# A change to a kernel

A Trainium2 kernel in raw Bass. Each change is traced through the code before it is run; then its result is given, and at the end why.

## The inputs

From the reference program:

~~~python
kernel_name = 'mk_flamingo_gated_d1_seqx_r4_2a80f2'
~~~

The reference program's inputs, by name, type and shape:

~~~text
x: float32 [4, 512, 512]
itok_BxS_13_99985: int32 [4, 512]
ctx_2048: float32 [4, 512, 512]
g_xattn: float32 [1]
g_ffn: float32 [1]
L0_ffn_gate_w: float32 [2048, 512]
L0_ffn_gate_b: float32 [2048]
L0_ffn_val_w: float32 [2048, 512]
L0_ffn_val_b: float32 [2048]
L0_ffn_out_w: float32 [512, 2048]
L0_ffn_out_b: float32 [512]
~~~

## The kernel

This version passes the check below. Parts that the changes do not touch are left out, as marked.

~~~python
import concourse.bass as bass
from concourse import mybir
from contextlib import ExitStack
def gated_block(nc, x, token_ids, ctx_w, g_xattn, g_ffn, gate_w, gate_b, val_w, val_b, out_w, out_b, out):
    f32, f16, bf16 = mybir.dt.float32, mybir.dt.float16, mybir.dt.bfloat16
    i32, u32 = mybir.dt.int32, mybir.dt.uint32
    ALU, ACT, AX = mybir.AluOpType, mybir.ActivationFunctionType, mybir.AxisListType
    P = 128
    B, S, D = x.shape
    N = B * S
    E = ctx_w.shape[0]
    H = gate_w.shape[0]
    KD = D // P
    TILES = N // P
    UNITS = TILES + E - 1
    COLS = N // P
    PER_EXPERT = 25000 // E
    HC = H // D
    G = H // P
    EPS = 1e-5
# ... lines 21 to 30 stand in the diff
    tok_v = token_ids.rearrange("b (q c) -> (b q) c", c=COLS)
    x1_rows = nc.dram_tensor("x1_rows", (N, ROW), f32, kind="Internal").ap()
    ctx = ExitStack()
    with ctx:
        def sb(name, shape, dt):
            return ctx.enter_context(nc.sbuf_tensor(name, shape, dt))
        def sem(name):
            return ctx.enter_context(nc.semaphore(name))
        raw = sb("raw", [P, 3 * G, D], f32)
        raw_flat = raw[:, :, :].rearrange("p g d -> p (g d)")
        tern = sb("tern", [P, 3 * G, D], bf16)
        w_hi = sb("w_hi", [P, E * KD, D], f16)
        w_lo = sb("w_lo", [P, E * KD, D], f16)
        xg = sb("xg", [P, XG, D], f32)
        h_sb = sb("h_sb", [P, D], f32)
        silu_sb = sb("silu_sb", [P, D], f32)
        gu_sb = sb("gu_sb", [P, D], f32)
        turned = sb("turned", [P, 4, D], f16)
        hT_hi, hT_lo, guT_hi, guT_lo = (turned[:, i, :] for i in range(4))
        x1_sb = sb("x1_sb", [P, 2, ROW], f32)
        sign_sb = sb("sign_sb", [P, 2, 2 * D], bf16)
        ident32 = sb("ident32", [P, P], f32)
        ident16 = sb("ident16", [P, P], bf16)
        ones32 = sb("ones32", [P, P], f32)
        ones16 = sb("ones16", [P, P], bf16)
# ... lines 56 to 62 stand in the diff
        mean_var = sb("mean_var", [P, 2], f32)
        rstd = sb("rstd", [P, 1], f32)
        bn6 = sb("bn6", [P, 2, 6], f32)
        halves = sb("halves", [P, 2], f32)
        magic = sb("magic", [P, 2], f32)
# ... lines 68 to 74 stand in the diff
        gam_sum = sb("gam_sum", [P, 3], f32)
        var_eps = sb("var_eps", [P, 2], f32)
        one = sb("one", [P, 1], f32)
# ... lines 78 to 106 stand in the diff
            at[0] += n
            return v if dt == f32 else v.bitcast(dt)
        bias_g, bias_v, bias_o = area(H), area(H), area(D)
        g_pre = area(2 * D).rearrange("p (b d) -> p b d", b=2)
        s_post = area(2 * D).rearrange("p (b d) -> p b d", b=2)
        v_pre = area(2 * D).rearrange("p (b d) -> p b d", b=2)
        x1_in = area(XG * ROW).rearrange("p (b d) -> p b d", b=XG)
        z = area(2 * H).rearrange("p (b d) -> p b d", b=2)
        xn = area(D)
        assert at[0] <= G * D * 2
# ... lines 117 to 122 left out
        y_out = area(2 * D).rearrange("p (b d) -> p b d", b=2)
        sc = area(16 * TILES).rearrange("p (t k) -> p t k", k=16)
        assert at[0] <= 3 * G * D
        bank = [ctx.enter_context(nc.psum_tensor(f"bank{i}", [P, D], f32)) for i in range(8)]
        hT_ps, a_ps, guT_ps, y_ps = bank[0:4]
# ... lines 128 to 135 stand in the diff
        o_ps = bank[7]
        tok_loaded, gates_loaded = sem("tok_loaded"), sem("gates_loaded")
        ctx_loaded = [sem(f"ctx_loaded{e}") for e in range(E)]
# ... lines 139 to 145 stand in the diff
        scattered = [sem(f"scattered{n}") for n in range(2)]
        rstd_made = sem("rstd_made")
        unit_bn, unit_aggr, x1_bn, x1_stats, eps_added, x1_ready = (
            sem("unit_bn"), sem("unit_aggr"), sem("x1_bn"), sem("x1_stats"), sem("eps_added"), sem("x1_ready"))
        h_made, hT_done, hThi_made, hTlo_made = sem("h_made"), sem("hT_done"), sem("hThi_made"), sem("hTlo_made")
        a_done, silu_made, gu_made = sem("a_done"), sem("silu_made"), sem("gu_made")
        guT_done, guThi_made, guTlo_made = sem("guT_done"), sem("guThi_made"), sem("guTlo_made")
        y_done, x1_made = sem("y_done"), sem("x1_made")
        abs_summed, gam_done, gam_step, gam_made = sem("abs_summed"), sem("gam_done"), sem("gam_step"), sem("gam_made")
        rounded, signed, wT_done, wT_kept = sem("rounded"), sem("signed"), sem("wT_done"), sem("wT_kept")
        bias_loaded = sem("bias_loaded")
        x1_loaded = [sem(f"x1_loaded{n}") for n in range(XG)]
        xn_made, x_step, xs_made, xq_made, xi_made, xiT_done, xiT_kept = (
            sem("xn_made"), sem("x_step"), sem("xs_made"), sem("xq_made"), sem("xi_made"), sem("xiT_done"), sem("xiT_kept"))
        g_done, v_done, g_made, v_made, s_made, z_made = (
            sem("g_done"), sem("v_done"), sem("g_made"), sem("v_made"), sem("s_made"), sem("z_made"))
        zmax_made, z_step, zs_made, zq_made, zi_made, ziT_done, ziT_kept = (
            sem("zmax_made"), sem("z_step"), sem("zs_made"), *([sem(f"{name}{half}") for half in range(2)] for name in (
                "zq_made", "zi_made", "ziT_done", "ziT_kept")))
        xs2_made, zs2_made, outgam_made = sem("xs2_made"), sem("zs2_made"), sem("outgam_made")
        o_done, o_made, biased, stored = sem("o_done"), sem("o_made"), sem("biased"), [sem("stored0"), sem("stored1")]
        block = ctx.enter_context(nc.Block())
        def flat(ap):
            return ap.rearrange("p a b -> p (a b)")
        @block.sync
        def _(sp):
            sp.dma_start(tok[:, :], tok_v).then_inc(tok_loaded, 16)
# ... lines 173 to 186 stand in the diff
            sp.dma_start(bias_o, out_b.partition_broadcast(P)).then_inc(bias_loaded, 16)
            for n in range(2):
                sp.wait_ge(scattered[n], 16 * ((UNITS + 1 - n) // 2))
            for t in range(XG):
                sp.dma_start(x1_in[:, t, :], x1_rows[t * P:(t + 1) * P, :]).then_inc(x1_loaded[t], 16)
            with sp.Fori(0, TILES // XG - 1) as r:
                for n in range(XG):
                    t = r * XG + n
                    sp.wait_ge(o_made, t + 1)
                    sp.dma_start(out_rows[bass.ds(t * P, P), :], y_out[:, n % 2, :]).then_inc(stored[n % 2], 16)
                    sp.dma_start(x1_in[:, n, :], x1_rows[bass.ds(t * P + XG * P, P), :]).then_inc(x1_loaded[n], 16)
            for t in range(TILES - XG, TILES):
                sp.wait_ge(o_made, t + 1)
                sp.dma_start(out_rows[t * P:(t + 1) * P, :], y_out[:, t % 2, :]).then_inc(stored[t % 2], 16)
            for n in range(2):
# ... lines 202 to 209 stand in the diff
            pool.wait_ge(consts_made, 1)
            nc.gpsimd.affine_select(out=before16[:, :], in_=before16[:, :], compare_op=ALU.is_gt, fill=0.0,
                                    base=0, pattern=[[1, P]], channel_multiplier=-1).then_inc(consts16, 1)
            nc.gpsimd.memset(ident32[:, :], 0.0).then_inc(consts_made, 1)
# ... lines 214 to 228 stand in the diff
                nc.gpsimd.indirect_dma_start(
# ... lines 230 to 235 stand in the diff
                    in_=x1_sb[:, j % 2, :], in_offset=None, bounds_check=N - 1, oob_is_err=False,
                ).then_inc(scattered[j % 2], 16)
            eps_adds = [0]
            def rstd_of(var, to, kind, stats, n, made):
                pool.wait_ge(stats, n + 1)
# ... lines 241 to 243 left out
                nc.gpsimd.tensor_tensor(eps, var, halves[:, 1:2], ALU.add).then_inc(eps_added, 1)
                eps_adds[0] += 1
                pool.wait_ge(eps_added, eps_adds[0])
                nc.gpsimd.tensor_tensor(to, eps, halves[:, 0:1], ALU.pow).then_inc(made, 1)
# ... lines 248 to 252 left out
            def round_pair(p):
                m = p // (G // 2)
                if p % (G // 2) == 0:
                    pool.wait_ge(gam_made, m + 1)
                    for q in range(4):
# ... lines 258 to 266 stand in the diff
            for j in range(UNITS + 2):
                if j + 2 < UNITS:
                    unit_rstd(j + 2)
# ... lines 270 to 276 stand in the diff
                    round_pair(2 * (j + 1 - W_SLOT) + 1)
            def zi_free(u):
# ... lines 279 to 285 stand in the diff
                                        ALU.add, ALU.mult).then_inc(zi_made[half], 1)
            def z_chunk(t, c):
                pool.wait_ge(s_made, HC * t + c + 1)
                pool.wait_ge(v_made, HC * t + c + 1)
                nc.gpsimd.tensor_tensor(flat(z[:, bass.ds(t % 2, 1), c * D:(c + 1) * D]), s_post[:, c % 2, :],
                                        v_pre[:, c % 2, :], ALU.mult).then_inc(z_made, 1)
            def add_bias(t):
                pool.wait_ge(xn_made, t + 1)
                v = flat(x1_in[:, bass.ds(t % XG, 1), 0:D])
                nc.gpsimd.tensor_tensor(v, v, bias_o, ALU.add).then_inc(biased, 1)
            pool.wait_ge(z_step, 1)
            def slot(t, before=True, before2=True, after=True, unit=True):
                if unit:
                    z_chunk(t, 0)
                if after:
                    add_bias(t + 1)
                if unit:
                    z_chunk(t, 1)
                if before2:
                    zi_free(t - 1)
                if unit:
                    z_chunk(t, 2)
                if before:
                    unshift_z(t, 0)
                if unit:
                    z_chunk(t, 3)
                if before:
                    unshift_z(t, 1)
# ... lines 314 to 318 left out
            slot(TILES - 1, after=False)
            slot(TILES, after=False, unit=False)
        @block.tensor
        def _(pe):
            pe.wait_ge(consts16, 3)
            pe.wait_ge(mask_made, 1)
            mask_flat = flat(mask[:, :, :])
            nc.tensor.matmul(prefix_ps, before16[:, :], mask_flat, start=True, stop=False)
            for s in range(1, COLS + 1):
                last = nc.tensor.matmul(prefix_ps[:, s * E:], ones16[:, :], mask_flat[:, 0:(COLS + 1 - s) * E],
                                        start=False, stop=(s == COLS))
            last.then_inc(prefix_done, 1)
            def ctx_group(n):
                e, kd = n // KD, n % KD
                if n == 0:
# ... lines 334 to 363 stand in the diff
            def turn_gu(j):
                pe.wait_ge(gu_made, j + 1)
                for k in range(KD):
                    last = nc.tensor.transpose(guT_ps[:, k * P:(k + 1) * P], gu_sb[:, k * P:(k + 1) * P], ident32[:, :])
                last.then_inc(guT_done, 1)
            def turn_pair(p, b, first=False):
                pe.wait_ge(signed, p + 1)
                if not first:
                    pe.wait_ge(wT_kept, p - 1)
                for i in range(2):
                    for k in range(KD):
# ... lines 375 to 386 stand in the diff
                    for b in range(2):
                        turn_pair(2 * (j - W_SLOT - 1) + b, b, first_pairs)
                if before:
                    pe.wait_ge(guTlo_made, j)
# ... lines 391 to 411 stand in the diff
            for b in range(2):
                turn_pair(PAIRS - 2 + b, b)
            def turn_x(t):
                pe.wait_ge(xi_made, t + 1)
                for k in range(KD):
                    last = nc.tensor.transpose(xiT_ps[:, k * P:(k + 1) * P], xi[:, k * P:(k + 1) * P], ident16[:, :])
                last.then_inc(xiT_done, 1)
            def gate_val(t, c, start=False):
                n = HC * t + c
                for m, (ps, made, done) in enumerate(((g_ps, g_made, g_done), (v_ps, v_made, v_done))):
                    if not (start and c < 2):
                        pe.wait_ge(made, n - 1)
                    for k in range(KD):
                        rhs = tern[:, m * G + c * KD:m * G + (c + 1) * KD, k * P:(k + 1) * P]
                        last = nc.tensor.matmul(ps[c % 2][:, :].rearrange("p (a b) -> p a b", b=P),
                                                flat(xiT[:, bass.ds(t % 2, 1), k * P:(k + 1) * P]), rhs, start=(k == 0), stop=(k == KD - 1))
                    last.then_inc(done, 1)
            def turn_z(t, half):
                pe.wait_ge(zi_made[half], t + 1)
                for k in range(G // 2):
                    c = half * H // 2 + k * P
                    last = nc.tensor.transpose(ziT_ps[half][:, k * P:(k + 1) * P], zi[:, c:c + P], ident16[:, :])
                last.then_inc(ziT_done[half], 1)
            def down(t, half, start=False):
# ... lines 436 to 438 left out
                for k in range(half * G // 2, (half + 1) * G // 2):
                    last = nc.tensor.matmul(o_ps[:, :], ziT[:, k, :], tern[:, 2 * G + k, :],
                                            start=(k == 0), stop=(k == G - 1))
                if half == 1:
                    last.then_inc(o_done, 1)
            def ffn_slot(t, unit=True, before=True, after=True, start=False, start_down=False):
# ... lines 445 to 456 left out
                if before:
                    down(t - 2, 1)
                if after:
                    turn_x(t + 1)
                if unit:
                    gate_val(t, 3)
            pe.wait_ge(wT_kept, PAIRS)
            turn_x(0)
            ffn_slot(0, before=False, start=True)
            ffn_slot(1, before=False)
            ffn_slot(2, start_down=True)
            with pe.Fori(3, TILES - 1) as t:
                ffn_slot(t)
            ffn_slot(TILES - 1, after=False)
            for t in (TILES, TILES + 1):
# ... lines 472 to 484 stand in the diff
            def silu(j):
                act.wait_ge(a_done, j + 1)
                nc.scalar.activation(silu_sb[:, :], a_ps[:, :], ACT.Silu, scale=1 / (H_SCALE * W_SCALE)).then_inc(silu_made, 1)
# ... lines 488 to 511 stand in the diff
                if unit:
                    silu(j)
                if after:
                    h_hi(j + 1)
# ... lines 516 to 528 stand in the diff
            def x_round(t):
                act.wait_ge(xs_made, t + 1)
                nc.scalar.activation(xq, xn, ACT.Identity, scale=flat(sc[:, bass.ds(t, 1), 2:3]),
                                     bias=magic[:, 0:1]).then_inc(xq_made, 1)
            def x_unshift(t, start=False):
# ... lines 534 to 536 left out
                nc.scalar.activation(xi, xq, ACT.Identity, bias=magic[:, 1:2]).then_inc(xi_made, 1)
            def x_keep(t):
                act.wait_ge(xiT_done, t + 1)
                nc.scalar.activation(flat(xiT[:, bass.ds(t % 2, 1), :]), xiT_ps, ACT.Copy).then_inc(xiT_kept, 1)
            def z_round(t, half, start=False):
# ... lines 542 to 545 left out
                nc.scalar.activation(zq[:, a:b], flat(z[:, bass.ds(t % 2, 1), a:b]), ACT.Identity,
                                     scale=flat(sc[:, bass.ds(t, 1), 12:13]), bias=magic[:, 0:1]).then_inc(zq_made[half], 1)
            def silu_gate(t, c, start=False):
# ... lines 549 to 552 left out
                nc.scalar.activation(s_post[:, c % 2, :], g_pre[:, c % 2, :], ACT.Silu).then_inc(s_made, 1)
            def z_keep(t, half):
                act.wait_ge(ziT_done[half], t + 1)
                nc.scalar.activation(flat(ziT[:, half * G // 2:(half + 1) * G // 2, :]), ziT_ps[half], ACT.Copy).then_inc(ziT_kept[half], 1)
# ... lines 557 to 583 left out
            with act.Fori(2, TILES - 1) as t:
                ffn_slot(t)
            ffn_slot(TILES - 1, after=False)
            ffn_slot(TILES, unit=False, after=False)
            ffn_slot(TILES + 1, unit=False, before=False, after=False)
        @block.vector
        def _(dve):
            steps = [0]
            def then(ins):
                steps[0] += 1
                ins.then_inc(route_step, 1)
                dve.wait_ge(route_step, steps[0])
            v = nc.vector
# ... lines 597 to 647 stand in the diff
            def norm(j):
                dve.wait_ge(rstd_made, j + 1)
                v.tensor_scalar(h_sb[:, :], unit_rows(j), mean_var[:, 0:1], rstd[:, 0:1],
                                ALU.subtract, ALU.mult).then_inc(h_made, 1)
            def unit_stats(j):
                dve.wait_ge(gathered[j % XG], j // XG * 16 + 16)
# ... lines 654 to 658 left out
            def h_low(j):
                dve.wait_ge(hThi_made, j + 1)
                v.scalar_tensor_tensor(hT_lo, hT_ps[:, :], H_SCALE, hT_hi, ALU.mult, ALU.subtract).then_inc(hTlo_made, 1)
            def gu(j):
                dve.wait_ge(silu_made, j + 1)
                v.scalar_tensor_tensor(gu_sb[:, :], a_ps[:, :], 1 / (H_SCALE * W_SCALE), silu_sb[:, :],
                                       ALU.mult, ALU.mult).then_inc(gu_made, 1)
            def gu_low(j):
                dve.wait_ge(guThi_made, j + 1)
                v.scalar_tensor_tensor(guT_lo, guT_ps[:, :], GU_SCALE, guT_hi, ALU.mult, ALU.subtract).then_inc(guTlo_made, 1)
            def x1(j):
# ... lines 670 to 672 left out
                v.scalar_tensor_tensor(x1_sb[:, j % 2, 0:D], y_ps[:, :], y_scale[:, 0:1], xg[:, j % XG, :],
                                       ALU.mult, ALU.add).then_inc(x1_made, 1)
                dve.wait_ge(x1_made, j + 1)
                v.bn_stats(bn6[:, 1, :], x1_sb[:, j % 2, 0:D]).then_inc(x1_bn, 1)
            def x1_aggr(j):
                dve.wait_ge(x1_bn, j + 1)
                v.bn_aggr(x1_sb[:, j % 2, MEAN:ROW], bn6[:, 1, :]).then_inc(x1_stats, 1)
            def keep_pair(p, b):
                dve.wait_ge(wT_done, p + 1)
# ... lines 682 to 706 stand in the diff
                if j >= 2:
                    x1_aggr(j - 2)
                if j < UNITS:
                    gu(j)
                if j + 1 < UNITS:
                    h_low(j + 1)
                if j + 2 < UNITS:
                    unit_stats(j + 2)
                if 0 <= j - W_SLOT - 1 < PAIRS // 2:
                    for b in range(2):
                        keep_pair(2 * (j - W_SLOT - 1) + b, b)
                if j + 2 < UNITS:
# ... lines 719 to 726 stand in the diff
            def col(t, k, w=1):
                return flat(sc[:, bass.ds(t, 1), k:k + w])
            def tile_rows(t):
                return flat(x1_in[:, bass.ds(t % XG, 1), 0:D])
            def tile_norm(t, start=False):
                if not start:
                    dve.wait_ge(xq_made, t)
                of = bass.ds(t % XG, 1)
                v.tensor_scalar(xn, tile_rows(t), flat(x1_in[:, of, MEAN:MEAN + 1]), flat(x1_in[:, of, RSTD:RSTD + 1]),
                                ALU.subtract, ALU.mult).then_inc(xn_made, 1)
            def x_max(t):
                dve.wait_ge(xn_made, t + 1)
                v.tensor_reduce(col(t, 0), xn, AX.X, ALU.max, apply_absolute_value=True).then_inc(x_step, 1)
            def x_gamma(t):
                dve.wait_ge(x_step, 2 * t + 1)
                v.tensor_scalar(col(t, 1), col(t, 0), 1e-5, 1 / QMAX, ALU.max, ALU.mult).then_inc(x_step, 1)
            def x_scales(t):
                dve.wait_ge(x_step, 2 * t + 2)
                v.reciprocal(col(t, 2), col(t, 1)).then_inc(xs_made, 1)
                v.tensor_scalar(col(t, 3, 2), gam[:, 0:2], col(t, 1), None, ALU.mult).then_inc(xs2_made, 1)
            def pre_gate(t, c, start=False):
# ... lines 748 to 753 left out
                v.scalar_tensor_tensor(g_pre[:, c % 2, :], g_ps[c % 2][:, :], col(t, 3), bias_g[:, c * D:(c + 1) * D],
                                       ALU.mult, ALU.add).then_inc(g_made, 1)
            def pre_val(t, c, start=False):
# ... lines 757 to 760 left out
                v.scalar_tensor_tensor(v_pre[:, c % 2, :], v_ps[c % 2][:, :], col(t, 4), bias_v[:, c * D:(c + 1) * D],
                                       ALU.mult, ALU.add).then_inc(v_made, 1)
# ... lines 763 to 766 left out
            def z_max_all(t):
                dve.wait_ge(zmax_made, HC * t + HC)
                v.tensor_reduce(col(t, 9), col(t, 5, 4), AX.X, ALU.max).then_inc(z_step, 1)
            def z_gamma(t):
                dve.wait_ge(z_step, 2 * t + 2)
                v.tensor_scalar(col(t, 11), col(t, 9), 1e-5, 1 / QMAX, ALU.max, ALU.mult).then_inc(z_step, 1)
# ... lines 773 to 856 left out
~~~

## The check

Each version is built for the chip and then run in the instruction-level simulator with its race detector on. The run must end, and the outputs must be finite and agree with the reference within bounds. A version can fail by a data race, a semaphore race, a deadlock, NaN or inf, wrong values, a read of memory that it has not written, or a refusal by the build. The simulator fills memory that was never written with NaN and refuses most reads of bytes that still belong to an earlier tile.

## Change 1, to the kernel above

~~~diff
--- before.py
+++ after.py
@@ -21,10 +21,12 @@
     MAGIC = 12582912.0
     H_SCALE, W_SCALE, GU_SCALE = 64.0, 256.0, 4.0
     QMAX = 127.0
+    CEIL = MAGIC * P
     OFF = 2 * N
     XG = 4
     MEAN, RSTD, ROW = D, D + 1, D + 2
     W_SLOT = 8
+    GAMMA_SLOT = (4, 8, 12)
     PAIRS = 3 * G // 2
     x_rows = x.rearrange("b s d -> (b s) d")
     out_rows = out.rearrange("b s d -> (b s) d")
@@ -56,7 +58,6 @@
         before16 = sb("before16", [P, P], bf16)
         mask = sb("mask", [P, COLS + 1, E], bf16)
         tok = sb("tok", [P, COLS], i32)
-        perm_sb = sb("perm_sb", [P, 3 * UNITS], f32)
         gather_at = sb("gather_at", [P, UNITS], u32)
         scatter_at = sb("scatter_at", [P, UNITS], u32)
         expert_row = sb("expert_row", [1, UNITS], i32)
@@ -68,7 +69,7 @@
         gates = sb("gates", [P, 2], f32)
         tanh_g = sb("tanh_g", [P, 2], f32)
         y_scale = sb("y_scale", [P, 1], f32)
-        abs_sum = sb("abs_sum", [P, 12], f32)
+        abs_sum = sb("abs_sum", [P, PAIRS], f32)
         gam = sb("gam", [P, 3], f32)
         inv_gam = sb("inv_gam", [P, 3], f32)
         out_gam = sb("out_gam", [P, 1], f32)
@@ -78,29 +79,23 @@
         route = h_sb[:, :]
         ge = route[:, 0:3 * COLS].rearrange("p (k c) -> p k c", k=3)
         tokf = route[:, 48:64]
-        tiles_of = route[:, 64:68]
-        tiles_raw = route[:, 68:72]
-        tile_base = route[:, 72:76]
-        base = route[:, 76:80]
+        ceiled = route[:, 64:68]
+        raised = route[:, 68:72]
+        base = route[:, 72:76]
         place = route[:, 80:144].rearrange("p (c e) -> p c e", e=E)
         place_m = route[:, 144:208].rearrange("p (c e) -> p c e", e=E)
         slot_f = route[:, 208:224]
         unit_a = route[:, 224:240]
         unit_f = route[:, 240:256]
         row_f = route[:, 256:272]
-        inv = route[:, 272:272 + UNITS]
-        inv2 = route[:, 300:300 + UNITS]
-        scat_f = route[:, 330:330 + UNITS]
-        perm_f = route[:, 360:360 + UNITS]
+        absent = route[:, 272:272 + UNITS]
         exp_f = route[:, 390:390 + 3 * UNITS].rearrange("p (k u) -> p k u", k=3)
         iotas = gu_sb[:, :]
-        iota_col = iotas[:, 0:P]
-        iota_row = iotas[:, P:P + 1]
-        iota_off = iotas[:, P + 1:P + 2]
-        iota_c = iotas[:, 160:160 + COLS]
-        row_hot = turned[:, :, :].rearrange("p a b -> p (a b)").bitcast(bf16).rearrange("p (c r) -> p c r", r=P)
-        unit_hot = silu_sb[:, :].bitcast(bf16)[:, 0:COLS * 3 * UNITS].rearrange(
-            "p (c k u) -> p c k u", c=COLS, k=3)
+        iota_unit = iotas[:, 0:UNITS]
+        iota_id = iotas[:, 32:32 + COLS]
+        iota_col = iotas[:, 64:128].bitcast(f16)
+        row_hot = turned[:, :, :].rearrange("p a b -> p (a b)").rearrange("p (c r) -> p c r", r=P)
+        unit_hot = silu_sb[:, 0:COLS * UNITS].bitcast(f16).rearrange("p (k c u) -> p k c u", k=2, c=COLS)
         at = [0]
         def area(n, dt=f32):
             v = raw_flat[:, at[0]:at[0] + n]
@@ -128,8 +123,9 @@
         wT_ps = [bank[4][:, :].bitcast(bf16), bank[5][:, :].bitcast(bf16)]
         small = bank[6]
         prefix_ps = small[:, 0:(COLS + 1) * E]
-        perm_ps = small[:, 128:128 + 3 * UNITS]
+        perm_ps = small[:, 128:128 + UNITS]
         gam_ps = bank[7]
+        ctx_bank = [bank[n] for n in (1, 2, 3, 4, 5, 7)]
         g_ps, v_ps = bank[0:2], bank[2:4]
         ziT_ps = wT_ps
         xiT_ps = bank[6][:, :].bitcast(bf16)[:, 0:D]
@@ -139,7 +135,9 @@
         raw_loaded = [sem(f"raw_loaded{n}") for n in range(12)]
         consts_made, consts32, consts16 = sem("consts_made"), sem("consts32"), sem("consts16")
         mask_made, prefix_done, hot_made, perm_done = sem("mask_made"), sem("prefix_done"), sem("hot_made"), sem("perm_done")
-        route_step, indices_made = sem("route_step"), sem("indices_made")
+        route_step, gather_ready, scatter_ready, experts_ready = (
+            sem("route_step"), sem("gather_ready"), sem("scatter_ready"), sem("experts_ready"))
+        unit_hot_made, silu_first = sem("unit_hot_made"), sem("silu_first")
         ctxT_done, whi_made, wlo_made = sem("ctxT_done"), sem("whi_made"), sem("wlo_made")
         tanh_made, yscale_made = sem("tanh_made"), sem("yscale_made")
         gathered = [sem(f"gathered{n}") for n in range(XG)]
@@ -173,14 +171,23 @@
             for e in range(E):
                 sp.dma_start(raw[:, 2 * G + KD * e:2 * G + KD * (e + 1), :],
                              ctx_w[e, :, :].rearrange("(c p) d -> p c d", p=P)).then_inc(ctx_loaded[e], 16)
-            for n, w in enumerate((gate_w, val_w)):
-                for q in range(4):
+            sp.dma_start(gates[:, 0:1], g_xattn.partition_broadcast(P)).then_inc(gates_loaded, 16)
+            sp.dma_start(gates[:, 1:2], g_ffn.partition_broadcast(P)).then_inc(gates_loaded, 16)
+            for q in range(XG):
+                sp.wait_ge(gathered[q], 16)
+            for n in range(12):
+                if n >= XG:
+                    sp.wait_ge(gathered[n % XG], 16 * (n // XG + 1))
+                m, q = n // 4, n % 4
+                if m < 2:
+                    w = (gate_w, val_w)[m]
                     rows = w[q * 4 * P:(q + 1) * 4 * P, :].rearrange("(g p) d -> p g d", p=P)
-                    sp.dma_start(raw[:, n * G + 4 * q:n * G + 4 * q + 4, :], rows).then_inc(raw_loaded[4 * n + q], 16)
-            sp.wait_ge(ctxT_done, E * KD)
-            for q in range(4):
-                cols = out_w[q * P:(q + 1) * P, :].rearrange("p (g m) -> p g m", m=P)
-                sp.dma_start(raw[:, 2 * G:3 * G, q * P:(q + 1) * P], cols).then_inc(raw_loaded[8 + q], 16)
+                    sp.dma_start(raw[:, m * G + 4 * q:m * G + 4 * q + 4, :], rows).then_inc(raw_loaded[n], 16)
+                else:
+                    if q == 0:
+                        sp.wait_ge(ctxT_done, E * KD)
+                    cols = out_w[q * P:(q + 1) * P, :].rearrange("p (g m) -> p g m", m=P)
+                    sp.dma_start(raw[:, 2 * G:3 * G, q * P:(q + 1) * P], cols).then_inc(raw_loaded[n], 16)
             sp.wait_ge(signed, G)
             sp.dma_start(bias_g, gate_b.partition_broadcast(P)).then_inc(bias_loaded, 16)
             sp.dma_start(bias_v, val_b.partition_broadcast(P)).then_inc(bias_loaded, 16)
@@ -202,8 +209,7 @@
                 sp.wait_ge(stored[n], 16 * TILES // 2)
         @block.gpsimd
         def _(pool):
-            nc.gpsimd.dma_start(gates[:, 0:1], g_xattn.partition_broadcast(P)).then_inc(gates_loaded, 16)
-            nc.gpsimd.dma_start(gates[:, 1:2], g_ffn.partition_broadcast(P)).then_inc(gates_loaded, 16)
+            nc.gpsimd.memset(one[:, :], 1.0).then_inc(consts32, 1)
             nc.gpsimd.memset(mask[:, COLS, :], 0.0).then_inc(consts16, 1)
             nc.gpsimd.memset(ones16[:, :], 1.0).then_inc(consts16, 1)
             nc.gpsimd.memset(before16[:, :], 1.0).then_inc(consts_made, 1)
@@ -214,15 +220,15 @@
             pool.wait_ge(consts_made, 2)
             nc.gpsimd.affine_select(out=ident32[:, :], in_=ident32[:, :], compare_op=ALU.not_equal, fill=1.0,
                                     base=0, pattern=[[-1, P]], channel_multiplier=1).then_inc(consts_made, 1)
+            for ap, pattern, first, step in ((iota_unit, [[P, UNITS]], 0, 0), (iota_id, [[1, COLS]], 1, COLS),
+                                             (iota_col, [[1, P]], 0, 0)):
+                nc.gpsimd.iota(ap, pattern=pattern, base=first, channel_multiplier=step,
+                               allow_small_or_imprecise_dtypes=True).then_inc(consts32, 1)
+            for ap, value in ((halves[:, 0:1], -0.5), (halves[:, 1:2], EPS),
+                              (magic[:, 0:1], MAGIC), (magic[:, 1:2], -MAGIC), (ones32[:, :], 1.0)):
+                nc.gpsimd.memset(ap, value).then_inc(consts32, 1)
             pool.wait_ge(consts_made, 3)
             nc.gpsimd.tensor_copy(ident16[:, :], ident32[:, :]).then_inc(consts16, 1)
-            for ap, pattern, first, step in ((iota_col, [[1, P]], 0, 0), (iota_row, [[0, 1]], 0, 1),
-                                             (iota_off, [[0, 1]], OFF, 1), (iota_c, [[1, COLS]], 0, 0)):
-                nc.gpsimd.iota(ap, pattern=pattern, base=first, channel_multiplier=step,
-                               allow_small_or_imprecise_dtypes=True).then_inc(consts32, 1)
-            for ap, value in ((ones32[:, :], 1.0), (halves[:, 0:1], -0.5), (halves[:, 1:2], EPS),
-                              (magic[:, 0:1], MAGIC), (magic[:, 1:2], -MAGIC), (one[:, :], 1.0)):
-                nc.gpsimd.memset(ap, value).then_inc(consts32, 1)
             def gather(j):
                 if j >= XG:
                     pool.wait_ge(x1_made, j - XG + 1)
@@ -230,6 +236,8 @@
                     out=xg[:, j % XG, :], out_offset=None, in_=x_rows,
                     in_offset=bass.IndirectOffsetOnAxis(ap=gather_at[:, j:j + 1], axis=0)).then_inc(gathered[j % XG], 16)
             def scatter(j):
+                if j == 0:
+                    pool.wait_ge(scatter_ready, 1)
                 pool.wait_ge(x1_ready, j + 1)
                 nc.gpsimd.indirect_dma_start(
                     out=x1_rows, out_offset=bass.IndirectOffsetOnAxis(ap=scatter_at[:, j:j + 1], axis=0),
@@ -258,9 +266,9 @@
                         pool.wait_ge(raw_loaded[4 * m + q], 16)
                 w = flat(raw[:, 2 * p:2 * p + 2, :])
                 nc.gpsimd.tensor_scalar(w, w, inv_gam[:, m:m + 1], magic[:, 0:1], ALU.mult, ALU.add).then_inc(rounded, 1)
-            pool.wait_ge(consts32, 10)
-            pool.wait_ge(indices_made, 3)
-            for j in range(3):
+            pool.wait_ge(consts32, 9)
+            pool.wait_ge(gather_ready, 1)
+            for j in range(XG):
                 gather(j)
             for j in range(2):
                 unit_rstd(j)
@@ -270,7 +278,7 @@
                 if j >= 2:
                     x1_rstd(j - 2)
                     scatter(j - 2)
-                if j + 3 < UNITS:
+                if XG <= j + 3 < UNITS:
                     gather(j + 3)
                 if W_SLOT <= j + 1 < W_SLOT + PAIRS // 2:
                     round_pair(2 * (j + 1 - W_SLOT))
@@ -279,7 +287,7 @@
                 for half in range(2):
                     pool.wait_ge(ziT_done[half], u)
             def unshift_z(u, half):
-                pool.wait_ge(consts32, 10)
+                pool.wait_ge(consts32, 9)
                 pool.wait_ge(zq_made[half], u)
                 a, b = half * H // 2, (half + 1) * H // 2
                 nc.gpsimd.tensor_scalar(zi[:, a:b], zq[:, a:b], magic[:, 1:2], one[:, 0:1],
@@ -334,30 +342,33 @@
                     pe.wait_ge(consts_made, 3)
                 if kd == 0:
                     pe.wait_ge(ctx_loaded[e], 16)
-                if n >= 4:
-                    pe.wait_ge(wlo_made, n - 3)
+                if n >= len(ctx_bank):
+                    pe.wait_ge(wlo_made, n - len(ctx_bank) + 1)
                 for c in range(KD):
-                    last = nc.tensor.transpose(bank[n % 4][:, c * P:(c + 1) * P],
+                    last = nc.tensor.transpose(ctx_bank[n % len(ctx_bank)][:, c * P:(c + 1) * P],
                                                raw[:, 2 * G + KD * e + c, kd * P:(kd + 1) * P], ident32[:, :])
                 last.then_inc(ctxT_done, 1)
             for n in range(4):
                 ctx_group(n)
-            pe.wait_ge(hot_made, 2)
+            pe.wait_ge(unit_hot_made, 1)
             for c in range(COLS):
-                last = nc.tensor.matmul(perm_ps, row_hot[:, c, :], unit_hot[:, c, :, :].rearrange("p k u -> p (k u)"),
+                pe.wait_ge(hot_made, c + 1)
+                last = nc.tensor.matmul(perm_ps, row_hot[:, c, :], unit_hot[:, 1, c, :],
                                         start=(c == 0), stop=(c == COLS - 1))
             last.then_inc(perm_done, 1)
-            for n in range(4, E * KD):
+            for n in range(4, E * KD - 2):
                 ctx_group(n)
             def turn_h(j):
                 pe.wait_ge(h_made, j + 1)
                 for k in range(KD):
                     last = nc.tensor.transpose(hT_ps[:, k * P:(k + 1) * P], h_sb[:, k * P:(k + 1) * P], ident32[:, :])
                 last.then_inc(hT_done, 1)
-            def product(acc, hi, lo, j):
+            def product(acc, hi, lo, j, wlo=None):
                 e4 = pe.value_load(expert_row[0:1, bass.ds(j, 1)], min_val=0, max_val=(E - 1) * KD)
-                for k in range(KD):
-                    for i, (a, w) in enumerate(((hi, w_hi), (hi, w_lo), (lo, w_hi))):
+                for i, (a, w) in enumerate(((hi, w_hi), (lo, w_hi), (hi, w_lo))):
+                    if i == 2 and wlo is not None:
+                        pe.wait_ge(wlo_made, wlo)
+                    for k in range(KD):
                         last = nc.tensor.matmul(acc[:, :], a[:, k * P:(k + 1) * P], flat(w[:, bass.ds(e4 + k, 1), :]),
                                                 start=(k == 0 and i == 0), stop=(k == KD - 1 and i == 2))
                 return last
@@ -375,12 +386,12 @@
                         c = i * D + k * P
                         last = nc.tensor.transpose(wT_ps[b][:, c:c + P], sign_sb[:, b, c:c + P], ident16[:, :])
                 last.then_inc(wT_done, 1)
-            def slot(j, before=True, unit=True, after=True, pairs=False, first_pairs=False):
+            def slot(j, before=True, unit=True, after=True, pairs=False, first_pairs=False, wlo=None):
                 if before:
                     turn_gu(j - 1)
                 if unit:
                     pe.wait_ge(hTlo_made, j + 1)
-                    product(a_ps, hT_hi, hT_lo, j).then_inc(a_done, 1)
+                    product(a_ps, hT_hi, hT_lo, j, wlo).then_inc(a_done, 1)
                 if after:
                     turn_h(j + 1)
                 if pairs:
@@ -391,21 +402,28 @@
                     if not (isinstance(j, int) and j == 1):
                         pe.wait_ge(x1_made, j - 1)
                     product(y_ps, guT_hi, guT_lo, j - 1).then_inc(y_done, 1)
-            pe.wait_ge(wlo_made, E * KD)
+            def sum_gamma(m):
+                pe.wait_ge(abs_summed, G // 2 * (m + 1))
+                pe.wait_ge(consts32, 9)
+                if m:
+                    pe.wait_ge(gam_made, m)
+                of = slice(G // 2 * m, G // 2 * (m + 1))
+                nc.tensor.matmul(gam_ps[:, of], ones32[:, :], abs_sum[:, of], start=True, stop=True).then_inc(gam_done, 1)
             turn_h(0)
-            pe.wait_ge(indices_made, 3)
-            for j in range(W_SLOT + 1):
-                slot(j, before=(j > 0))
-                if j in (2, 4, 6):
-                    m = j // 2 - 1
-                    pe.wait_ge(abs_summed, 4 * (m + 1))
-                    pe.wait_ge(consts32, 10)
-                    if m:
-                        pe.wait_ge(gam_made, m)
-                    nc.tensor.matmul(gam_ps[:, 4 * m:4 * m + 4], ones32[:, :], abs_sum[:, 4 * m:4 * m + 4],
-                                     start=True, stop=True).then_inc(gam_done, 1)
+            for n in range(E * KD - 2, E * KD):
+                ctx_group(n)
+            pe.wait_ge(whi_made, E * KD)
+            pe.wait_ge(experts_ready, 1)
+            slot(0, before=False, wlo=E * KD)
+            for j in range(1, W_SLOT + 1):
+                slot(j)
+                if j in GAMMA_SLOT:
+                    sum_gamma(GAMMA_SLOT.index(j))
             slot(W_SLOT + 1, pairs=True, first_pairs=True)
-            with pe.Fori(W_SLOT + 2, UNITS - 1) as j:
+            with pe.Fori(W_SLOT + 2, GAMMA_SLOT[2] + 1) as j:
+                slot(j, pairs=True)
+            sum_gamma(2)
+            with pe.Fori(GAMMA_SLOT[2] + 1, UNITS - 1) as j:
                 slot(j, pairs=True)
             slot(UNITS - 1, after=False, pairs=True)
             slot(UNITS, unit=False, after=False, pairs=True)
@@ -472,13 +490,13 @@
                 ffn_slot(t, unit=False, after=False)
         @block.scalar
         def _(act):
-            act.wait_ge(gates_loaded, 32)
-            nc.scalar.activation(tanh_g[:, :], gates[:, :], ACT.Silu).then_inc(tanh_made, 1)
-            act.wait_ge(tanh_made, 1)
-            nc.scalar.activation(tanh_g[:, :], gates[:, :], ACT.Tanh).then_inc(tanh_made, 1)
-            for n in range(E * KD):
+            act.wait_ge(consts32, 1)
+            nc.scalar.activation(tanh_g[:, 0:1], one[:, :], ACT.Silu).then_inc(silu_first, 1)
+            def w_high(n):
                 act.wait_ge(ctxT_done, n + 1)
-                nc.scalar.activation(w_hi[:, n, :], bank[n % 4][:, :], ACT.Copy, scale=W_SCALE).then_inc(whi_made, 1)
+                nc.scalar.activation(w_hi[:, n, :], ctx_bank[n % len(ctx_bank)][:, :], ACT.Copy, scale=W_SCALE).then_inc(whi_made, 1)
+            for n in range(E * KD - 2):
+                w_high(n)
             def h_hi(j):
                 act.wait_ge(hT_done, j + 1)
                 nc.scalar.activation(hT_hi, hT_ps[:, :], ACT.Copy, scale=H_SCALE).then_inc(hThi_made, 1)
@@ -488,24 +506,28 @@
             def gu_hi(j):
                 act.wait_ge(guT_done, j + 1)
                 nc.scalar.activation(guT_hi, guT_ps[:, :], ACT.Copy, scale=GU_SCALE).then_inc(guThi_made, 1)
-            def sum_abs(n):
-                act.wait_ge(raw_loaded[n], 16)
-                if n >= 8:
+            def sum_abs(p):
+                if p < G:
+                    act.wait_ge(raw_loaded[p // 2], 16)
+                elif p == G:
                     for q in range(4):
                         act.wait_ge(raw_loaded[8 + q], 16)
-                if n:
-                    act.wait_ge(abs_summed, n)
-                nc.scalar.activation(sign_sb[:, :, :].rearrange("p a b -> p (a b)"), flat(raw[:, 4 * n:4 * n + 4, :]), ACT.Abs,
-                                     accum_out=abs_sum[:, n:n + 1]).then_inc(abs_summed, 1)
+                if p:
+                    act.wait_ge(abs_summed, p)
+                nc.scalar.activation(flat(tern[:, 2 * p:2 * p + 2, :]), flat(raw[:, 2 * p:2 * p + 2, :]), ACT.Abs,
+                                     accum_out=abs_sum[:, p:p + 1]).then_inc(abs_summed, 1)
             def sign_pair(p, b, first=False):
                 act.wait_ge(rounded, p + 1)
-                if first:
-                    act.wait_ge(abs_summed, 12)
-                else:
+                if not first:
                     act.wait_ge(wT_done, p - 1)
                 nc.scalar.activation(sign_sb[:, b, :], flat(raw[:, bass.ds(2 * p, 2), :]), ACT.Sign,
                                      bias=magic[:, 1:2]).then_inc(signed, 1)
             h_hi(0)
+            for n in range(E * KD - 2, E * KD):
+                w_high(n)
+            act.wait_ge(gates_loaded, 32)
+            act.wait_ge(silu_first, 1)
+            nc.scalar.activation(tanh_g[:, :], gates[:, :], ACT.Tanh).then_inc(tanh_made, 1)
             def slot(j, before=True, unit=True, after=True, pairs=False, first_pairs=False):
                 if before:
                     gu_hi(j - 1)
@@ -516,13 +538,11 @@
                 if pairs:
                     for b in range(2):
                         sign_pair(2 * (j - W_SLOT) + b, b, first_pairs)
-            for j in range(W_SLOT):
-                slot(j, before=(j > 0))
-                if j < 6:
-                    sum_abs(2 * j)
-                    sum_abs(2 * j + 1)
-            slot(W_SLOT, pairs=True, first_pairs=True)
-            with act.Fori(W_SLOT + 1, UNITS - 1) as j:
+            for j in range(PAIRS // 2):
+                slot(j, before=(j > 0), pairs=(j >= W_SLOT), first_pairs=(j == W_SLOT))
+                sum_abs(2 * j)
+                sum_abs(2 * j + 1)
+            with act.Fori(PAIRS // 2, UNITS - 1) as j:
                 slot(j, pairs=True)
             slot(UNITS - 1, after=False, pairs=True)
             slot(UNITS, unit=False, after=False, pairs=True)
@@ -597,51 +617,45 @@
             dve.wait_ge(tok_loaded, 16)
             then(v.tensor_copy(tokf, tok[:, :]))
             for k in range(1, E):
-                then(v.tensor_scalar(ge[:, k - 1, :], tokf, float(PER_EXPERT * k), None, ALU.is_ge))
-            then(v.tensor_scalar(mask[:, 0:COLS, 0], ge[:, 0, :], -1.0, 1.0, ALU.mult, ALU.add))
+                last = v.tensor_scalar(ge[:, k - 1, :], tokf, float(PER_EXPERT * k), None, ALU.is_ge)
+            then(last)
+            v.tensor_scalar(mask[:, 0:COLS, 0], ge[:, 0, :], -1.0, 1.0, ALU.mult, ALU.add)
             for k in range(1, E - 1):
-                then(v.tensor_tensor(mask[:, 0:COLS, k], ge[:, k - 1, :], ge[:, k, :], ALU.subtract))
+                v.tensor_tensor(mask[:, 0:COLS, k], ge[:, k - 1, :], ge[:, k, :], ALU.subtract)
             v.tensor_copy(mask[:, 0:COLS, E - 1], ge[:, E - 2, :]).then_inc(mask_made, 1)
+            v.memset(base[:, 0:1], 0.0)
             dve.wait_ge(prefix_done, 1)
-            dve.wait_ge(consts16, 1)
-            then(v.tensor_scalar(tiles_raw, prefix_ps[:, COLS * E:(COLS + 1) * E], 1 / P, (P - 1) / (2 * P), ALU.mult, ALU.add))
-            then(v.tensor_scalar(tiles_of, tiles_raw, MAGIC, MAGIC, ALU.add, ALU.subtract))
-            then(v.memset(tile_base[:, 0:1], 0.0))
+            then(v.tensor_scalar(raised, prefix_ps[:, COLS * E:(COLS + 1) * E], (P - 1) / 2, CEIL, ALU.add, ALU.add))
+            then(v.tensor_scalar(ceiled, raised, -CEIL, None, ALU.add))
             for k in range(1, E):
-                then(v.tensor_tensor(tile_base[:, k:k + 1], tile_base[:, k - 1:k], tiles_of[:, k - 1:k], ALU.add))
-            then(v.tensor_scalar(base, tile_base, float(P), None, ALU.mult))
+                then(v.tensor_tensor(base[:, k:k + 1], base[:, k - 1:k], ceiled[:, k - 1:k], ALU.add))
             then(v.tensor_tensor(place, prefix_ps[:, 0:COLS * E].rearrange("p (c e) -> p c e", e=E),
                                  base.unsqueeze(1).broadcast_to([P, COLS, E]), ALU.add))
             then(v.tensor_tensor(place_m, place, mask[:, 0:COLS, :], ALU.mult))
             then(v.tensor_reduce(slot_f, place_m, AX.X, ALU.add))
-            then(v.tensor_scalar(unit_a, slot_f, 1 / P, (P - 1) / (2 * P), ALU.mult, ALU.subtract))
-            then(v.tensor_scalar(unit_f, unit_a, MAGIC, MAGIC, ALU.add, ALU.subtract))
-            then(v.scalar_tensor_tensor(row_f, unit_f, -float(P), slot_f, ALU.mult, ALU.add))
-            dve.wait_ge(consts32, 10)
-            v.tensor_tensor(row_hot, iota_col.unsqueeze(1).broadcast_to([P, COLS, P]),
-                            row_f.unsqueeze(2).broadcast_to([P, COLS, P]), ALU.is_equal).then_inc(hot_made, 1)
-            then(v.tensor_tensor(unit_hot[:, :, 0, :], iota_col[:, 0:UNITS].unsqueeze(1).broadcast_to([P, COLS, UNITS]),
-                                 unit_f.unsqueeze(2).broadcast_to([P, COLS, UNITS]), ALU.is_equal))
-            then(v.tensor_scalar(unit_hot[:, :, 1, :], unit_hot[:, :, 0, :], iota_row, None, ALU.mult))
-            v.tensor_tensor(unit_hot[:, :, 2, :], unit_hot[:, :, 0, :],
-                            iota_c.unsqueeze(2).broadcast_to([P, COLS, UNITS]), ALU.mult).then_inc(hot_made, 1)
-            then(v.tensor_scalar(exp_f[:, 0, :], iota_col[:, 0:UNITS], tile_base[:, 1:2], None, ALU.is_ge))
+            then(v.tensor_scalar(unit_a, slot_f, -(P - 1) / 2, CEIL, ALU.add, ALU.add))
+            then(v.tensor_scalar(unit_f, unit_a, -CEIL, None, ALU.add))
+            then(v.tensor_tensor(row_f, slot_f, unit_f, ALU.subtract))
+            dve.wait_ge(consts32, 9)
+            for c in range(COLS):
+                v.tensor_scalar(row_hot[:, c, :], iota_col, row_f[:, c:c + 1], None, ALU.is_equal).then_inc(hot_made, 1)
+                if c == 0:
+                    then(v.tensor_tensor(unit_hot[:, 0, :, :], iota_unit.unsqueeze(1).broadcast_to([P, COLS, UNITS]),
+                                         unit_f.unsqueeze(2).broadcast_to([P, COLS, UNITS]), ALU.is_equal))
+                    v.tensor_tensor(unit_hot[:, 1, :, :], unit_hot[:, 0, :, :],
+                                    iota_id.unsqueeze(2).broadcast_to([P, COLS, UNITS]), ALU.mult).then_inc(unit_hot_made, 1)
+            dve.wait_ge(perm_done, 1)
+            v.tensor_scalar(gather_at[:, :], perm_ps, -1.0, 0.0, ALU.add, ALU.max).then_inc(gather_ready, 1)
+            then(v.tensor_scalar(absent, perm_ps, 0.5, float(OFF), ALU.is_lt, ALU.mult))
+            v.scalar_tensor_tensor(scatter_at[:, :], perm_ps, -1.0, absent, ALU.add, ALU.add).then_inc(scatter_ready, 1)
+            then(v.tensor_scalar(exp_f[:, 0, :], iota_unit, base[:, 1:2], None, ALU.is_ge))
             for k in range(2, E):
-                then(v.scalar_tensor_tensor(exp_f[:, k - 1, :], iota_col[:, 0:UNITS], tile_base[:, k:k + 1],
+                then(v.scalar_tensor_tensor(exp_f[:, k - 1, :], iota_unit, base[:, k:k + 1],
                                             exp_f[:, k - 2, :], ALU.is_ge, ALU.add))
-            v.tensor_scalar(expert_row[:, :], exp_f[0:1, E - 2, :], float(KD), None, ALU.mult).then_inc(indices_made, 1)
-            dve.wait_ge(perm_done, 1)
-            then(v.tensor_copy(perm_sb[:, :], perm_ps))
-            count, perm_p, perm_c = (perm_sb[:, k * UNITS:(k + 1) * UNITS] for k in range(3))
-            then(v.scalar_tensor_tensor(perm_f, perm_p, float(COLS), perm_c, ALU.mult, ALU.add))
-            v.tensor_copy(gather_at[:, :], perm_f).then_inc(indices_made, 1)
-            then(v.tensor_scalar(inv, count, -1.0, 1.0, ALU.mult, ALU.add))
-            then(v.tensor_scalar(inv2, inv, iota_off, None, ALU.mult))
-            then(v.tensor_tensor(scat_f, inv2, perm_f, ALU.add))
-            v.tensor_copy(scatter_at[:, :], scat_f).then_inc(indices_made, 1)
+            v.tensor_scalar(expert_row[:, :], exp_f[0:1, E - 2, :], float(KD), None, ALU.mult).then_inc(experts_ready, 1)
             def w_low(n):
                 dve.wait_ge(whi_made, n + 1)
-                v.scalar_tensor_tensor(w_lo[:, n, :], bank[n % 4][:, :], W_SCALE, w_hi[:, n, :],
+                v.scalar_tensor_tensor(w_lo[:, n, :], ctx_bank[n % len(ctx_bank)][:, :], W_SCALE, w_hi[:, n, :],
                                        ALU.mult, ALU.subtract).then_inc(wlo_made, 1)
             def unit_rows(j):
                 return flat(xg[:, bass.ds(j % XG, 1), :])
@@ -682,25 +696,28 @@
                 v.tensor_copy(flat(tern[:, 2 * p:2 * p + 2, :]), wT_ps[b]).then_inc(wT_kept, 1)
             def gamma(m):
                 dve.wait_ge(gam_done, m + 1)
-                v.tensor_reduce(gam_sum[:, m:m + 1], gam_ps[:, 4 * m:4 * m + 4], AX.X, ALU.add).then_inc(gam_step, 1)
+                v.tensor_reduce(gam_sum[:, m:m + 1], gam_ps[:, G // 2 * m:G // 2 * (m + 1)], AX.X, ALU.add).then_inc(gam_step, 1)
                 dve.wait_ge(gam_step, 2 * m + 1)
                 v.tensor_scalar(gam[:, m:m + 1], gam_sum[:, m:m + 1], 1 / (H * D), 1e-5, ALU.mult, ALU.max).then_inc(gam_step, 1)
                 dve.wait_ge(gam_step, 2 * m + 2)
                 v.reciprocal(inv_gam[:, m:m + 1], gam[:, m:m + 1]).then_inc(gam_made, 1)
-            for n in range(8):
+            for n in range(4):
                 w_low(n)
             unit_stats(0)
-            for n in range(8, 12):
+            for n in range(4, 6):
                 w_low(n)
             norm(0)
+            for n in range(6, 9):
+                w_low(n)
             unit_stats(1)
-            for n in range(12, E * KD):
+            w_low(9)
+            h_low(0)
+            norm(1)
+            for n in range(10, E * KD):
                 w_low(n)
-            dve.wait_ge(tanh_made, 2)
+            dve.wait_ge(tanh_made, 1)
             v.tensor_scalar(y_scale[:, :], tanh_g[:, 0:1], 1 / (GU_SCALE * W_SCALE), None, ALU.mult).then_inc(yscale_made, 1)
             dve.wait_ge(yscale_made, 1)
-            h_low(0)
-            norm(1)
             for j in range(UNITS + 1):
                 if j >= 1:
                     gu_low(j - 1)
@@ -719,8 +736,8 @@
                     norm(j + 2)
                 if j >= 1:
                     x1(j - 1)
-                if j in (2, 4, 6):
-                    gamma(j // 2 - 1)
+                if j in GAMMA_SLOT:
+                    gamma(GAMMA_SLOT.index(j))
             x1_aggr(UNITS - 1)
             for b in range(2):
                 keep_pair(PAIRS - 2 + b, b)
~~~

### Trace

1. Hunks in order.
 - Constants: `CEIL`, `GAMMA_SLOT`; `perm_sb` dropped; `abs_sum` becomes [P, PAIRS].
 - Route and iota views in `h_sb`, `gu_sb`, `turned`, `silu_sb` are re-cut, and the hot matrices become f16.
 - PSUM: `perm_ps` has UNITS columns in bank 6. `ctx_bank` is banks 1, 2, 3, 4, 5, 7.
 - Semaphores: `indices_made` splits in three; `unit_hot_made` and `silu_first` are new.
 - SP: gates load here; the raw loads are paced by `gathered`.
 - Pool: constants reordered, `consts32` total changed; four first gathers.
 - PE: six context banks, perm matmul per column, `product` reordered with `wlo`, `wait_ge(wlo_made, E * KD)` before `turn_h(0)` removed, gamma sums moved.
 - ACT: Silu warm-up, `w_high`, `sum_abs` per pair into `tern`.
 - DVE: routing arithmetic, a new `w_low` order, gamma slots.

2. Sizes. `tokf` has 16 columns, so COLS = 16, N = 2048, TILES = 16. `ceiled` has four columns, so E = 4 and UNITS = 19. A bank [P, D] f32 of 2 KiB gives D = 512, KD = 4, E*KD = 16. The old twelve `abs_sum` columns of 4 groups cover 48 = 3*G, so G = 16, PAIRS = 24.

3. Does the rounding hold? CEIL = 1.5 * 2^30, where fp32 steps by 128. Count 0 gives 63.5, rounded to 0; 1 gives 64.5, to 128; 128 gives 191.5, to 128; 129 gives 192.5, to 256. For slots, 127 - 63.5 rounds to 0 and 128 - 63.5 = 64.5 rounds to 128. `unit_f` is 128 times the unit, which matches `iota_unit` with pattern `[[P, UNITS]]`. `row_f` is then slot minus that. Values are right.

4. f16 range. `iota_id` reaches 1 + 16*127 + 15 = 2048, exact in f16. `row_hot` takes 16*128 = 2048 halfwords, the size of `turned`. `unit_hot` takes 2*16*19 = 608, which is 304 words of `silu_sb`. An absent slot gives perm 0: the gather index is max(-1, 0) = 0, the scatter index 4096 - 1 = 4095, above N - 1, hence skipped. Closed.

5. Constants counts. `consts32`: `one` 1, iotas 3, memsets 5, in all 9. Every printed wait says 9, and ACT waits 1, met by the memset of `one`, first in Pool order. `consts16` reaches 3 before the moved `ident16` copy, and the PE waits 3. `ident16` is first read in `turn_pair`, behind `signed`, behind `rounded`, a later Pool instruction. Closed.

6. DVE routing without a wait per step. The `ge` writes are followed by `then(last)`; the Trainium skill on the Vector engine gives a strict FIFO, and the last one's increment is awaited. The bare `memset(base[:, 0:1])` is followed by two awaited steps before `base` is read. `unit_hot[:, 0]` is awaited before its product. The PE waits `unit_hot_made` 1 and `hot_made` c + 1. Closed.

7. Perm bank. `perm_ps` shares bank 6 with `prefix_ps`; DVE reads the prefix in `place` before `hot_made`, so the perm matmul's start comes later. DVE reads `perm_ps` after `perm_done`, and context groups avoid bank 6. Closed.

8. Context rotation. `ctx_group(n)` for n >= 6 waits `wlo_made` n - 5: group 6 waits 1, group 13 waits 8, group 14 waits 9, group 15 waits 10. Each reuses the bank of n - 6, which `w_low(n - 6)` has finished. Within the rotation it is right.

9. Deadlock in the prologue? DVE runs `w_low` 0 to 3, `unit_stats(0)`, 4 and 5, `norm(0)`, 6 to 8, `unit_stats(1)`, 9, `h_low(0)`. The PE needs `wlo_made` 8 for group 13, then `h_made` 1 for `turn_h(0)`; both come before `h_low(0)`. ACT does `w_high` 0 to 13, then `h_hi(0)`. `turn_h(0)` writes bank 0, outside `ctx_bank`. Groups 14 and 15 need 9 and 10, met by `w_low(8)` and `w_low(9)`. No cycle.

10. What guards the hand-over of banks to slot 0? The old `pe.wait_ge(wlo_made, E * KD)` before `turn_h(0)` is gone. The PE now does
 `pe.wait_ge(whi_made, E * KD)`, `pe.wait_ge(experts_ready, 1)`, then `slot(0, before=False, wlo=E * KD)`, which waits `hTlo_made` 1 and enters `product(a_ps, ...)`.
 In `product` the wait `if i == 2 and wlo is not None` comes only before the third term. Terms i = 0 and i = 1 write eight matmuls into `a_ps` first, the very first with start=True.
 `a_ps` is bank[1]. Context groups in bank 1 are n = 0, 6, 12, since 12 % 6 = 0. Group 12 is read by `w_high(12)`, ordered by `whi_made` 16, and by `w_low(12)`, which reads `ctx_bank[12 % 6]`, bank 1.

11. Is `w_low(12)` ordered before those matmuls by another path? DVE order after `w_low(9)` is `h_low(0)`, `norm(1)`, then `w_low(10)`, `(11)`, `(12)`. The PE's strongest DVE evidence is `hTlo_made` 1, from `h_low(0)`, and `wlo_made` 10, from `w_low(9)`. Both precede `w_low(12)` in the queue. `whi_made` 16 comes from ACT, which waits only on PE transposes there, and `experts_ready` is older still. `w_low(12)` itself waits only `whi_made` 13. Nothing orders its read of bank 1 against the PE writes, in either direction. `norm(1)` even sits between, so the PE can go first while DVE is busy.
 The Trainium skill's PSUM page says a TensorE write and a VectorE read in one bank and quadrant at once collide, and asks for a guard by bank. If the PE wins, `w_lo[:, 12, :]` is also computed from matmul sums.

12. The others: group 13 is in bank 2 (`guT_ps`), 14 in bank 3, 15 in bank 4. The first writes of banks 2 and 3 come in slot 1, after the `wlo_made` 16 wait inside slot 0. Only bank 1 is exposed.

13. Remaining places. `sum_abs(p)` writes `tern` pair p at ACT slot p // 2; `keep_pair(p)` follows `signed` p + 1 and so the later ACT `sign_pair(p)`. `abs_summed` 8, 16, 24 arrive at ACT slots 3, 7, 11, before gamma at 4, 8, 12. Fori(10, 13) then `sum_gamma(2)` covers slot 12. SP's raw load 11 needs gather 11, issued at Pool trip 8 after `x1_made` 8; DVE trip 8 reaches `x1(7)` on ACT's slot 8, whose own `sum_abs(16)` comes later. No cycle.

14. Weighing. Routing, counts and pacing hold up. The one fault is certain as a missing order on every schedule: the first eight matmuls of slot 0 write bank 1 with nothing ordering `w_low(12)`'s read of it. Wrong values would only be its consequence. The race detector is expected to report PE against DVE on bank 1.

Verdict before the run: it fails with a data race (chance of passing: 4 in 100).

### Result

The version failed with a data race.

~~~text
PsumBankConflict: PSUM bank conflict (core 0): PE WRITE(bank1) and the earlier DVE READ(bank1) both use PSUM bank 1, partitions 0-31, and nothing orders them: the earlier instruction is DVE instruction #65 and engine PE is only synchronized with DVE instructions through #61.
Prior Instruction I-3775 : DVE TensorScalarPtr wait:S[whi_made]>=13 out=[dt.float16@w_lo_set+6144:[[8192, 128], [1, 512]]] in=[dt.float32@bank1_set:[[512, 128], [1, 512]], 256, dt.float16@w_hi_set+6144:[[8192, 128], [1, 512]]] op0=AluOpType.mult reverse0=False op1=AluOpType.subtract reverse1=False apply_transpose=False is_tensor_scalar_addr=False is_scalar_tensor_tensor=True is_tensor_tensor_scan=False negate_second_output=False  update:S[wlo_made]++1
Current Instruction I-886 :  PE Matmult out=[dt.float32@bank1_set:[[512, 128], [1, 512]]] in=[dt.float16@w_hi_set:R[PE_tmp_884][[8192, 128], [1, 512]], dt.float16@turned_set:[[2048, 128], [1, 128]]] start_tensor_calc=True stop_tensor_calc=False tile_size=(128, 128) tile_position=(0, 0) 
~~~

## Trying a fix

Steps 10 and 11 found it: DVE #65 is `w_low(12)`, by its wait `whi_made` 13; #61 is `h_low(0)`; PE I-886 is slot 0's opening matmul. PE needs `wlo_made` 13 before that, while 14 to 16 may still wait for the third term.

~~~diff
--- before.py
+++ after.py
@@ -414,4 +414,5 @@
                 ctx_group(n)
             pe.wait_ge(whi_made, E * KD)
+            pe.wait_ge(wlo_made, E * KD - 3)
             pe.wait_ge(experts_ready, 1)
             slot(0, before=False, wlo=E * KD)
~~~

The thirteenth `wlo_made` increment is that of `w_low(12)`, so its read of bank 1 now precedes the first matmul into `a_ps`. No cycle arises: `w_low(12)` needs `whi_made` 13 and follows `norm(1)`, and neither needs slot 0. Later increments come from the same DVE queue, after the counted ones. Banks 2 to 4 stay behind `wlo_made` 16. A later fault that this stop hid, perhaps in left-out lines, is the remaining risk. Chance of passing: 88 in 100.

The patched version passed the check.

The pass confirms that `pe.wait_ge(wlo_made, E * KD - 3)` supplies the missing order, without a deadlock, though the patched version was not run on a chip. The patch cures the fault. It gives up the overlap of slot 0's first two terms with `w_low(10)` to `w_low(12)`, but keeps their overlap with the last three low parts. No other bank needs the wait.

## Why change 1 failed

The deciding rule is that two engines' accesses to one PSUM bank and quadrant must be ordered. It comes from the message and from the Trainium skill's PSUM page. Before the change, `pe.wait_ge(wlo_made, E * KD)` ahead of `turn_h(0)` protected these lines. That page says an overlap raises `PSUM_COLLISION` and colliding reads return wrong data, so a chip is exposed too. A PE that ran first would also spoil `w_lo` (not run).

The trace in hindsight. The forecast was right. Steps 10 and 11 decided it: `wlo` is awaited only before the third term, and the PE's DVE evidence ends at `h_low(0)`. Step 12 holds too: groups 13, 14 and 15 are in banks 2, 3 and 4, which the later full wait covers. The first result settles the named pair. The patched version, with the same bank rotation, routing, gamma slots and load pacing, passed in the simulator. That pass settles nothing about the chip. The trace named no second fault, and none appeared.

To carry over. When a full wait before reused PSUM banks is moved into an accumulation, find each other engine's last access to the accumulator's own bank under the new rotation, and check that it is ordered before the first matmul, not only before a later term.
